# A change to a kernel

A Trainium2 kernel in Tile for eight cores. Each change is traced through the code before it is run; then its result is given, and at the end why.

## The inputs

From the reference program:

~~~python
kernel_name = 'mk_xattn_seq_d2_seqx_r4_41390c'
~~~

The reference program's inputs, by name, type and shape, before any split over the cores:

~~~text
x: bfloat16 [32, 128, 1024]
ctx_4096: bfloat16 [32, 128, 1024]
L0_xattn_Wq: bfloat16 [128, 128]
L0_xattn_bq: bfloat16 [128]
L0_xattn_Wk: bfloat16 [128, 128]
L0_xattn_bk: bfloat16 [128]
L0_xattn_Wv: bfloat16 [128, 128]
L0_xattn_bv: bfloat16 [128]
L0_xattn_Wo: bfloat16 [128, 128]
L0_xattn_bo: bfloat16 [128]
L0_xattn_gn_w: bfloat16 [128]
L0_xattn_gn_b: bfloat16 [128]
L1_xattn_Wq: bfloat16 [1024, 1024]
L1_xattn_Aq: bfloat16 [1024, 16]
L1_xattn_Bq: bfloat16 [16, 1024]
L1_xattn_Wk: bfloat16 [1024, 256]
L1_xattn_Ak: bfloat16 [1024, 16]
L1_xattn_Bk: bfloat16 [16, 256]
L1_xattn_Wv: bfloat16 [1024, 256]
L1_xattn_Av: bfloat16 [1024, 16]
L1_xattn_Bv: bfloat16 [16, 256]
L1_xattn_Wo: bfloat16 [1024, 1024]
L1_xattn_Ao: bfloat16 [1024, 16]
L1_xattn_Bo: bfloat16 [16, 1024]
~~~

## The kernel

This version passes the check below. Lines that stand in the diff are not repeated here, as marked.

~~~python
import math
import concourse.bass as bass
from concourse import mybir
from concourse.libnrt import (
    PhysicalAddress,
    get_dma_mask_from_physical,
    logical_to_physical_core_id,
)
BF = mybir.dt.bfloat16
F32 = mybir.dt.float32
ALU = mybir.AluOpType
ACT = mybir.ActivationFunctionType
AX = mybir.AxisListType
ENG = mybir.EngineType
NB = 4
C = 128
L = 1024
KC = 8
EPS = 1e-5
def input_shard_spec():
    eight = ("core_a", "core_b", "hbm")
    return {"x": (eight, None, None), "ctx_4096": (eight, None, None)}
def kernel(tc, ins, outs):
    nc = tc.nc
    out = outs[0]
    x_d, y_d = ins["x"], ins["ctx_4096"]
    i0 = lambda n: ins["L0_xattn_" + n]
    i1 = lambda n: ins["L1_xattn_" + n]
    col = lambda ap: ap[:].unsqueeze(1)
    from contextlib import ExitStack
    with ExitStack() as es:
        cst = es.enter_context(tc.tile_pool(name="cst", bufs=1))
        wts = es.enter_context(tc.tile_pool(name="wts", bufs=1))
# ... lines 34 to 42 stand in the diff
            nc.sync.dma_start(out=y[b][:], in_=y_d[b, :, :])
        w0 = {}
        for n in ("Wq", "Wk", "Wo", "Wv"):
            w0[n] = cst.tile([C, C], BF, name="l0" + n)
# ... lines 47 to 133 stand in the diff
        wT = cst.tile([128, 3, 128], BF, name="wT")
# ... lines 135 to 334 stand in the diff
            nc.vector.tensor_copy(out=ctxT[b][:], in_=pt2[:])
        SW = 512
        def o_proj(b, cc):
# ... lines 338 to 353 stand in the diff
                root = logical_to_physical_core_id(arm.logical - me, arm.node_id_4, trn_type="TRN2")
                if me == 0:
                    inc = sum(
                        bin(get_dma_mask_from_physical(
                            logical_to_physical_core_id(arm.logical + r, arm.node_id_4, trn_type="TRN2"), root)).count("1")
                        for r in range(1, 8))
                    if b == 0:
                        cc.wait_entry_barrier(synchronizes=[recv[b][:]])
                    cc.wait_inc(cc.sems[b], inc, acquire=[recv[b][:]])
                else:
                    pa = PhysicalAddress.from_phys(root, node_id=arm.node_id_4)
                    cc.remote_dma(recv[b][:, me - 1, :], ob[b][:], remote_sem=cc.sems[b],
                                  pid=pa.pnc, routing_id=pa.rid,
                                  dma_engine_mask=get_dma_mask_from_physical(arm.pa.phys, root))
            for arm in tc.SwitchCoreId([ENG.SP], n=SW):
                if arm.logical % 8 == 0:
                    nc.sync.dma_start(
                        out=out[:, :, :].rearrange("(r b) p h -> b p r h", b=NB)[b][:, 1:8, :],
                        in_=recv[b][:])
        with tc.collective(replica_groups=[list(range(8))], shared_outs=[t[:] for t in recv], sems=NB) as cc:
            q_proj(0)
            attn(0)
            q_proj(1)
            attn(1)
            o_proj(0, cc)
            attn(2)
            o_proj(1, cc)
            attn(3)
            o_proj(2, cc)
            o_proj(3, cc)
~~~

## The check

Each version is built for the chip and then run in the instruction-level simulator with its race detector on. The run must end, and the outputs must be finite and agree with the reference within bounds. A version can fail by a data race, a semaphore race, a deadlock, NaN or inf, wrong values, a read of memory that it has not written, or a refusal by the build. The simulator fills memory that was never written with NaN and refuses most reads of bytes that still belong to an earlier tile. Tile gives a tile its slot at its first write; tiles of one tag take their slots in the order in which the code first writes them, while other ready work may be reordered; a deadlock over slots is found when the kernel is built.

## Change 1, to the kernel above

~~~diff
--- before.py
+++ after.py
@@ -34,9 +34,17 @@
         big = es.enter_context(tc.tile_pool(name="big", bufs=1))
         wk2 = es.enter_context(tc.tile_pool(name="wk2", bufs=2))
         rcv = es.enter_context(tc.tile_pool(name="rcv", bufs=1))
+        drm = es.enter_context(tc.tile_pool(name="drm", bufs=1, space=bass.MemoryType.DRAM))
         psS = es.enter_context(tc.tile_pool(name="psS", bufs=2, space=bass.MemoryType.PSUM))
         psP = es.enter_context(tc.tile_pool(name="psP", bufs=2, space=bass.MemoryType.PSUM))
         psM = es.enter_context(tc.tile_pool(name="psM", bufs=2, space=bass.MemoryType.PSUM))
+        kp = lambda ap: ap[:, :].rearrange("(k p) n -> p k n", p=128)
+        SC0 = 1.0 / math.sqrt(128.0)
+        SC1 = 1.0 / math.sqrt(32.0)
+        idb = cst.tile([128, 128], BF, name="idb")
+        nc.gpsimd.memset(idb[:], 0.0)
+        nc.gpsimd.affine_select(out=idb[:], in_=idb[:], compare_op=ALU.not_equal, fill=1.0,
+                                base=0, pattern=[[-1, 128]], channel_multiplier=1)
         y = [big.tile([C, L], BF, name=f"y{b}") for b in range(NB)]
         x = [big.tile([C, L], BF, name=f"x{b}") for b in range(NB)]
         for b in range(NB):
@@ -47,87 +55,80 @@
             nc.scalar.dma_start(out=w0[n][:], in_=i0(n)[:, :])
         for b in range(NB):
             nc.scalar.dma_start(out=x[b][:], in_=x_d[b, :, :])
-        wk = wts.tile([128, KC, 256], BF, name="wk")
-        wv = wts.tile([128, KC, 256], BF, name="wv")
-        nc.sync.dma_start(out=wk[:], in_=i1("Wk")[:, :].rearrange("(k p) n -> p k n", p=128))
-        nc.sync.dma_start(out=wv[:], in_=i1("Wv")[:, :].rearrange("(k p) n -> p k n", p=128))
-        vb = cst.tile([C, 1], BF, name="vb_bv")
-        vbo = cst.tile([C, 1], BF, name="vb_bo")
-        vbq = cst.tile([1, C], BF, name="vb_bq")
-        vbk = cst.tile([1, C], BF, name="vb_bk")
-        vbq32 = cst.tile([33, C], BF, name="vb_bq32")
+        bk4 = cst.tile([4, C], BF, name="bk4")
+        bq36 = cst.tile([36, C], BF, name="bq36")
+        vb = cst.tile([C, 1], BF, name="vb")
+        vbo = cst.tile([C, 1], BF, name="vbo")
         vgw = cst.tile([C, 1], BF, name="vgw")
         vgb = cst.tile([C, 1], BF, name="vgb")
-        nc.gpsimd.dma_start(out=vbq[:], in_=i0("bq")[:].unsqueeze(0))
-        nc.gpsimd.dma_start(out=vbk[:], in_=i0("bk")[:].unsqueeze(0))
-        nc.gpsimd.dma_start(out=vbq32[32:33, :], in_=i0("bq")[:].unsqueeze(0))
-        nc.gpsimd.dma_start(out=vb[:], in_=col(i0("bv")))
-        nc.gpsimd.dma_start(out=vbo[:], in_=col(i0("bo")))
-        nc.gpsimd.dma_start(out=vgw[:], in_=col(i0("gn_w")))
-        nc.gpsimd.dma_start(out=vgb[:], in_=col(i0("gn_b")))
-        idb = cst.tile([128, 128], BF, name="idb")
-        nc.gpsimd.memset(idb[:], 0.0)
-        nc.gpsimd.affine_select(out=idb[:], in_=idb[:], compare_op=ALU.not_equal, fill=1.0,
-                                base=0, pattern=[[-1, 128]], channel_multiplier=1)
+        gwB = cst.tile([C, C], BF, name="gwB")
+        nc.gpsimd.dma_start(out=bk4[:], in_=i0("bk")[:].unsqueeze(0).to_broadcast([4, C]))
+        nc.gpsimd.dma_start(out=bq36[32:36, :], in_=i0("bq")[:].unsqueeze(0).to_broadcast([4, C]))
         msk = cst.tile([128, 8, 16], BF, name="msk")
         nc.gpsimd.memset(msk[:], 0.0)
         nc.gpsimd.affine_select(out=msk[:], in_=msk[:], compare_op=ALU.is_ge, fill=-1e30,
                                 base=0, pattern=[[-16, 8], [0, 16]], channel_multiplier=1)
         nc.gpsimd.affine_select(out=msk[:], in_=msk[:], compare_op=ALU.is_ge, fill=-1e30,
                                 base=15, pattern=[[16, 8], [0, 16]], channel_multiplier=-1)
-        sel = cst.tile([128, 8, 128], BF, name="sel")
-        nc.vector.memset(sel[:], 0.0)
-        for s in range(4):
-            nc.vector.tensor_copy(
-                out=sel[32 * s : 32 * s + 32, :, :],
-                in_=idb[32 * s : 32 * s + 32, 32 * s : 32 * s + 8].unsqueeze(2).to_broadcast([32, 8, 128]),
-            )
-        onesN = cst.tile([128, 128], F32, name="onesN")
-        nc.vector.memset(onesN[:], 1.0 / (C * L))
-        zer = cst.tile([128, 128], F32, name="zer")
-        nc.vector.memset(zer[:], 0.0)
-        nhalf = cst.tile([128, 1], F32, name="nhalf")
-        nc.vector.memset(nhalf[:], -0.5)
+        nc.gpsimd.dma_start(out=vb[:], in_=col(i0("bv")))
+        nc.gpsimd.dma_start(out=vbo[:], in_=col(i0("bo")))
+        nc.gpsimd.dma_start(out=vgw[:], in_=col(i0("gn_w")))
+        nc.gpsimd.dma_start(out=vgb[:], in_=col(i0("gn_b")))
+        nc.gpsimd.dma_start(out=gwB[:], in_=i0("gn_w")[:].unsqueeze(0).to_broadcast([C, C]))
         akv = cst.tile([128, KC, 32], BF, name="akv")
         aq = cst.tile([128, KC, 32], BF, name="aq")
-        ao = cst.tile([128, KC, 128], BF, name="ao")
+        ao = cst.tile([128, KC, 32], BF, name="ao")
         bkv = cst.tile([128, 512], BF, name="bkv")
         bq = cst.tile([128, 1024], BF, name="bq")
         bo = cst.tile([128, 1024], BF, name="bo")
-        nc.gpsimd.memset(aq[:], 0.0)
-        nc.gpsimd.memset(ao[:], 0.0)
-        nc.gpsimd.memset(bkv[:], 0.0)
-        nc.gpsimd.memset(bq[:], 0.0)
-        nc.gpsimd.memset(bo[:], 0.0)
-        kp = lambda ap: ap[:, :].rearrange("(k p) n -> p k n", p=128)
-        nc.gpsimd.dma_start(out=akv[:, :, 0:16], in_=kp(i1("Ak")))
-        nc.gpsimd.dma_start(out=akv[:, :, 16:32], in_=kp(i1("Av")))
+        yT = big.tile([128, KC, NB, 132], BF, name="yT")
+        xT = big.tile([128, KC, NB, 132], BF, name="xT", tag="xT")
+        S36 = cst.tile([128, 64], F32, name="S36")
+        l36 = cst.tile([36, 128], F32, name="l36")
+        r36 = cst.tile([36, NB, 128], F32, name="r36")
+        Lc = cst.tile([1, 36], BF, name="Lc")
+        nhalf = cst.tile([128, NB], F32, name="nhalf")
+        onesN = cst.tile([128, 128], F32, name="onesN")
+        onesB = cst.tile([128, 128], BF, name="onesB")
+        sel = cst.tile([128, 8, 128], BF, name="sel")
+        v = big.tile([128, NB, 8, 33], BF, name="v")
+        nm = [cst.tile([128, 4, 32], BF, name=f"nm{i}") for i in range(2)]
+        nc.vector.memset(yT[:, :, :, 128:129], 1.0)
+        nc.vector.memset(bkv[:], 0.0)
+        nc.vector.memset(S36[:], 0.0)
+        nc.vector.memset(l36[:], 0.0)
+        nc.vector.memset(r36[:], 0.0)
+        nc.vector.memset(Lc[:], float(L))
+        nc.vector.memset(xT[:, :, :, 128:129], 1.0)
+        nc.vector.memset(onesN[:], 1.0 / (C * L))
+        nc.vector.memset(onesB[:], 1.0)
+        nc.vector.memset(nhalf[:], -0.5)
+        nc.vector.memset(aq[:], 0.0)
+        nc.vector.memset(bq[:], 0.0)
+        nc.vector.memset(ao[:], 0.0)
+        nc.vector.memset(bo[:], 0.0)
+        nc.vector.memset(v[:, :, :, 32:33], 1.0)
+        for i in range(2):
+            nc.vector.memset(nm[i][:], 0.0)
+        nc.vector.memset(sel[:], 0.0)
+        wk = wts.tile([128, KC, 256], BF, name="wk")
+        wv = wts.tile([128, KC, 256], BF, name="wv")
+        nc.sync.dma_start(out=akv[:, :, 0:16], in_=kp(i1("Ak")))
+        nc.sync.dma_start(out=akv[:, :, 16:32], in_=kp(i1("Av")))
+        nc.sync.dma_start(out=wk[:], in_=kp(i1("Wk")))
         for s in range(4):
-            nc.gpsimd.dma_start(out=bkv[32 * s : 32 * s + 16, 0:256], in_=i1("Bk")[:, :])
-            nc.gpsimd.dma_start(out=bkv[32 * s + 16 : 32 * s + 32, 256:512], in_=i1("Bv")[:, :])
+            nc.sync.dma_start(out=bkv[32 * s : 32 * s + 16, 0:256], in_=i1("Bk")[:, :])
+            nc.sync.dma_start(out=bkv[32 * s + 16 : 32 * s + 32, 256:512], in_=i1("Bv")[:, :])
+        nc.sync.dma_start(out=wv[:], in_=kp(i1("Wv")))
+        wq = [wts.tile([128, 2, 1024], BF, name=f"wq{h}") for h in range(4)]
+        wo = [wts.tile([128, 2, 1024], BF, name=f"wo{h}") for h in range(4)]
+        ld = lambda t, n, h: nc.sync.dma_start(
+            out=t[h][:], in_=i1(n)[256 * h : 256 * h + 256, :].rearrange("(k p) n -> p k n", p=128))
+        for h in range(4):
+            ld(wq, "Wq", h)
         nc.gpsimd.dma_start(out=aq[:, :, 0:16], in_=kp(i1("Aq")))
         for s in range(4):
             nc.gpsimd.dma_start(out=bq[32 * s : 32 * s + 16, :], in_=i1("Bq")[:, :])
-        nc.gpsimd.dma_start(out=ao[:, :, 0:16], in_=kp(i1("Ao")))
-        nc.gpsimd.dma_start(out=bo[0:16, :], in_=i1("Bo")[:, :])
-        stage = lambda n: [wts.tile([128, 2, 1024], BF, name=f"{n}{h}", tag=f"stage{h}") for h in range(4)]
-        wqs = stage("wqs")
-        for h in range(4):
-            nc.sync.dma_start(out=wqs[h][:], in_=i1("Wq")[256 * h : 256 * h + 256, :].rearrange("(k p) n -> p k n", p=128))
-        wqp = wts.tile([128, KC, 2, 512], BF, name="wqp")
-        bqp = cst.tile([128, 2, 512], BF, name="bqp")
-        perm = lambda ap: ap.rearrange("p (g j d) -> p j g d", g=4, j=4, d=32)
-        unperm = lambda ap: ap.rearrange("p (j g d) -> p j g d", g=4, j=4, d=32)
-        for hh in range(2):
-            hs = slice(512 * hh, 512 * hh + 512)
-            nc.gpsimd.tensor_copy(out=unperm(bqp[:, hh, :]), in_=perm(bq[:, hs]))
-        for k in range(KC):
-            for hh in range(2):
-                hs = slice(512 * hh, 512 * hh + 512)
-                nc.gpsimd.tensor_copy(out=unperm(wqp[:, k, hh, :]), in_=perm(wqs[k // 2][:, k % 2, hs]))
-        wos = stage("wos")
-        for h in range(4):
-            nc.sync.dma_start(out=wos[h][:], in_=i1("Wo")[256 * h : 256 * h + 256, :].rearrange("(k p) n -> p k n", p=128))
         ptw = psM.tile([128, 3, 128], BF, name="ptw", tag="m")
         for i, n in enumerate(("Wq", "Wk", "Wo")):
             nc.tensor.transpose(ptw[:, i, :], w0[n][:], idb[:])
@@ -135,200 +136,246 @@
         nc.vector.tensor_copy(out=wT[:], in_=ptw[:])
         wqkf = cst.tile([128, 256], F32, name="wqkf")
         nc.scalar.copy(out=wqkf[:], in_=ptw[:, 0:2, :])
-        SC0 = 1.0 / math.sqrt(128.0)
-        R = [cst.tile([128, 128], F32, name=f"R{b}") for b in range(NB)]
-        Cc = [cst.tile([128, 128], F32, name=f"Cc{b}") for b in range(NB)]
-        bql = cst.tile([1, 128], F32, name="bql")
-        nc.vector.tensor_scalar(out=bql[:], in0=vbq[:], scalar1=float(L) * SC0, scalar2=None, op0=ALU.mult)
-        for b in range(NB):
-            nc.gpsimd.memset(R[b][:], 0.0)
-            nc.gpsimd.memset(Cc[b][:], 0.0)
-            nc.vector.tensor_copy(out=R[b][32:33, :], in_=vbq32[32:33, :])
-            nc.vector.tensor_copy(out=Cc[b][0:1, :], in_=vbk[:])
-        yT = big.tile([128, KC, NB * C], BF, name="yT")
-        x1T = big.tile([128, KC, NB * C], BF, name="x1T")
-        cv = cst.tile([128, NB], F32, name="cv")
-        st = cst.tile([128, NB, 2], F32, name="st")
-        o32 = [None] * NB
-        def l0_a(b):
-            s_col = wk2.tile([128, 1], F32, name="s_col")
-            junk = wk2.tile([128, L], BF, name="junk")
-            nc.scalar.activation(out=junk[:], in_=y[b][:], func=ACT.Copy, accum_out=s_col[:])
-            sb = wk2.tile([128, 128], F32, name="sb")
-            nc.scalar.activation(out=sb[:], in_=zer[:], func=ACT.Identity, bias=s_col[:])
+        d4 = lambda p0: idb[p0 : p0 + 4, p0 : p0 + 4].unsqueeze(2).to_broadcast([4, 4, 128])
+        nc.vector.tensor_tensor(out=r36[0:4, :, :], in0=bk4[:].unsqueeze(1).to_broadcast([4, 4, 128]),
+                                in1=d4(0), op=ALU.mult)
+        nc.vector.tensor_copy(out=l36[32:36, :], in_=bq36[32:36, :])
+        def flip(src, dst, b):
             pt = psM.tile([128, KC, 128], BF, name="pt", tag="m")
             for k in range(KC):
-                nc.tensor.transpose(pt[:, k, :], y[b][:, 128 * k : 128 * k + 128], idb[:])
-            nc.vector.tensor_copy(out=yT[:, :, 128 * b : 128 * b + 128], in_=pt[:])
-            pg = psP.tile([128, 512], F32, name="pg", tag="p")
-            for k in range(KC):
-                blk = yT[:, k, 128 * b : 128 * b + 128]
-                nc.tensor.matmul(pg[:, 0:128], lhsT=blk, rhs=blk, start=(k == 0), stop=(k == KC - 1))
-            g = wk2.tile([128, 128], BF, name="g")
-            nc.scalar.copy(out=g[:], in_=pg[:, 0:128])
-            pr = psM.tile([128, 256], F32, name="pr", tag="m")
-            nc.tensor.matmul(pr[:], lhsT=sb[:], rhs=wqkf[:], start=True, stop=True)
-            nc.vector.scalar_tensor_tensor(out=R[b][0:1, :], in0=pr[0:1, 0:128], scalar=SC0, in1=bql[:],
-                                           op0=ALU.mult, op1=ALU.add)
-            nc.scalar.mul(out=Cc[b][32:33, :], in_=pr[32:33, 128:256], mul=SC0)
-            p1 = psM.tile([128, 128], F32, name="p1", tag="m")
-            nc.tensor.matmul(p1[:], lhsT=g[:], rhs=wT[:, 1, :], start=True, stop=True)
-            t1 = wk2.tile([128, 128], BF, name="t1")
-            nc.scalar.mul(out=t1[:], in_=p1[:], mul=SC0)
-            ps = psM.tile([128, 128], F32, name="ps", tag="m")
-            nc.tensor.matmul(ps[:], lhsT=idb[:], rhs=msk[:], start=True, stop=False)
-            nc.tensor.matmul(ps[:], lhsT=R[b][:], rhs=Cc[b][:], start=False, stop=False)
-            nc.tensor.matmul(ps[:], lhsT=wT[:, 0, :], rhs=t1[:], start=False, stop=True)
-            nm0 = wk2.tile([128, 1], F32, name="nm0")
-            nc.vector.tensor_reduce(out=nm0[:], in_=ps[:], axis=AX.X, op=ALU.max, negate=True)
-            a_e = wk2.tile([128, 128], F32, name="a_e")
-            a_s = wk2.tile([128, 1], F32, name="a_s")
-            nc.scalar.activation(out=a_e[:], in_=ps[:], func=ACT.Exp, bias=nm0[:], accum_out=a_s[:])
-            a_r = wk2.tile([128, 1], F32, name="a_r")
-            nc.vector.reciprocal(out=a_r[:], in_=a_s[:])
-            a_n = wk2.tile([128, 128], BF, name="a_n")
-            nc.vector.tensor_scalar(out=a_n[:], in0=a_e[:], scalar1=a_r[:], scalar2=None, op0=ALU.mult)
-            pb = psM.tile([128, 128], F32, name="pb", tag="m")
-            nc.tensor.matmul(pb[:], lhsT=a_n[:], rhs=wT[:, 2, :], start=True, stop=True)
-            b1 = wk2.tile([128, 128], BF, name="b1")
-            nc.scalar.copy(out=b1[:], in_=pb[:])
-            pm = psM.tile([128, 132], F32, name="pm", tag="m")
-            nc.tensor.matmul(pm[:, 0:128], lhsT=w0["Wv"][:], rhs=b1[:], start=True, stop=True)
-            nc.tensor.matmul(pm[:, 128:129], lhsT=b1[:], rhs=vb[:], start=True, stop=True)
-            mt = wk2.tile([128, 128], BF, name="mt")
-            nc.scalar.copy(out=mt[:], in_=pm[:, 0:128])
-            nc.vector.tensor_tensor(out=cv[:, b : b + 1], in0=pm[:, 128:129], in1=vbo[:], op=ALU.add)
-            po = psS.tile([128, 1024], F32, name="po", tag="s")
+                nc.tensor.transpose(pt[:, k, :], src[b][:, 128 * k : 128 * k + 128], idb[:])
+            nc.vector.tensor_copy(out=dst[:, :, b, 0:128], in_=pt[:])
+        def gram(src, pg, b):
+            for k in range(KC):
+                nc.tensor.matmul(pg[:, b // 2, 132 * (b % 2) : 132 * (b % 2) + 129], lhsT=src[:, k, b, 0:128],
+                                 rhs=src[:, k, b, 0:129], start=(k == 0), stop=(k == KC - 1))
+        def parts(pg):
+            w = pg[:, :, 0:264].rearrange("p i (j n) -> p i j n", n=132)
+            return w[:, :, :, 0:128], w[:, :, :, 128:129]
+        four = lambda t: t[:].rearrange("p (i j) n -> p i j n", i=2)
+        pg = psS.tile([128, 2, 512], F32, name="pg", tag="s")
+        for b in range(NB):
+            flip(y, yT, b)
+            gram(yT, pg, b)
+        pgG, pgS = parts(pg)
+        nc.vector.tensor_copy(
+            out=S36[:].rearrange("p (r c) -> p r c", c=32)[:, :, 0:4].rearrange("p r (i j) -> p r i j", i=2),
+            in_=pgS.squeeze(3).unsqueeze(1).to_broadcast([128, 2, 2, 2]))
+        g = cst.tile([128, NB, 128], BF, name="g")
+        nc.scalar.copy(out=four(g), in_=pgG)
+        pr = psM.tile([128, 256], F32, name="pr", tag="m")
+        nc.tensor.matmul(pr[0:36, :], lhsT=S36[:, 0:36], rhs=wqkf[:], start=True, stop=False)
+        nc.tensor.matmul(pr[0:36, 128:256], lhsT=Lc[:], rhs=bk4[0:1, :], start=False, stop=True)
+        p1 = psM.tile([128, NB, 128], F32, name="p1", tag="m")
+        for b in range(NB):
+            nc.tensor.matmul(p1[:, b, :], lhsT=g[:, b, :], rhs=wT[:, 1, :], start=True, stop=True)
+        nc.vector.scalar_tensor_tensor(out=r36[32:36, :, :], in0=pr[32:36, 128:256].unsqueeze(1).to_broadcast([4, 4, 128]),
+                                       scalar=SC0, in1=d4(32), op0=ALU.mult, op1=ALU.mult)
+        nc.vector.tensor_scalar(out=l36[0:4, :], in0=pr[0:4, 0:128], scalar1=SC0, scalar2=None, op0=ALU.mult)
+        t1 = cst.tile([128, NB, 128], BF, name="t1")
+        nc.scalar.mul(out=t1[:], in_=p1[:], mul=SC0)
+        rep = lambda t: t.unsqueeze(1).to_broadcast([128, NB, 128])
+        ps = psM.tile([128, NB, 128], F32, name="ps", tag="m")
+        nc.tensor.matmul(ps[:], lhsT=idb[:], rhs=rep(msk[:].rearrange("p a b -> p (a b)")), start=True, stop=False)
+        nc.tensor.matmul(ps[:], lhsT=l36[:], rhs=r36[:], start=False, stop=False)
+        nc.tensor.matmul(ps[:], lhsT=wT[:, 0, :], rhs=t1[:], start=False, stop=True)
+        nm0 = cst.tile([128, NB], F32, name="nm0")
+        nc.vector.tensor_reduce(out=nm0[:], in_=ps[:], axis=AX.X, op=ALU.max, negate=True)
+        a_e = cst.tile([128, NB, 128], F32, name="a_e")
+        a_s = cst.tile([128, NB], F32, name="a_s")
+        for b in range(NB):
+            nc.scalar.activation(out=a_e[:, b, :], in_=ps[:, b, :], func=ACT.Exp, bias=nm0[:, b : b + 1],
+                                 accum_out=a_s[:, b : b + 1])
+        a_r = cst.tile([128, NB], F32, name="a_r")
+        nc.vector.reciprocal(out=a_r[:], in_=a_s[:])
+        a_n = cst.tile([128, NB, 128], BF, name="a_n")
+        nc.vector.tensor_tensor(out=a_n[:], in0=a_e[:], in1=a_r[:].unsqueeze(2).to_broadcast([128, NB, 128]), op=ALU.mult)
+        pb = psM.tile([128, NB, 128], F32, name="pb", tag="m")
+        for b in range(NB):
+            nc.tensor.matmul(pb[:, b, :], lhsT=a_n[:, b, :], rhs=wT[:, 2, :], start=True, stop=True)
+        b1 = cst.tile([128, NB, 128], BF, name="b1")
+        nc.scalar.copy(out=b1[:], in_=pb[:])
+        pm = psM.tile([128, NB, 128], F32, name="pm", tag="m")
+        nc.tensor.matmul(pm[:], lhsT=idb[:], rhs=rep(idb[:]), start=True, stop=False)
+        nc.tensor.matmul(pm[:], lhsT=w0["Wv"][:], rhs=b1[:], start=False, stop=True)
+        m32 = cst.tile([128, NB, 128], F32, name="m32")
+        nc.scalar.copy(out=m32[:], in_=pm[:])
+        pcv = psM.tile([128, NB], F32, name="pcv", tag="m")
+        for b in range(NB):
+            nc.tensor.matmul(pcv[:, b : b + 1], lhsT=b1[:, b, :], rhs=vb[:], start=True, stop=True)
+        cv2 = cst.tile([128, NB], F32, name="cv2")
+        nc.vector.tensor_tensor(out=cv2[:], in0=pcv[:], in1=vbo[:].to_broadcast([128, NB]), op=ALU.add)
+        pgx = psS.tile([128, 2, 512], F32, name="pgx", tag="s")
+        for b in range(NB):
+            flip(x, xT, b)
+            gram(xT, pgx, b)
+        pxG, pxS = parts(pgx)
+        gx = cst.tile([128, NB, 128], F32, name="gx")
+        nc.scalar.copy(out=four(gx), in_=pxG)
+        sx = cst.tile([128, NB], F32, name="sx")
+        nc.vector.tensor_copy(out=sx[:].rearrange("p (i j) -> p i j", i=2), in_=pxS.squeeze(3))
+        pu0 = psM.tile([128, NB], F32, name="pu0", tag="m")
+        for b in range(NB):
+            nc.tensor.matmul(pu0[:, b : b + 1], lhsT=m32[:, b, :], rhs=sx[:, b : b + 1], start=True, stop=True)
+        pz = psM.tile([128, NB, 128], F32, name="pz", tag="m")
+        for b in range(NB):
+            nc.tensor.matmul(pz[:, b, :], lhsT=gx[:, b, :], rhs=m32[:, b, :], start=True, stop=True)
+        st = cst.tile([128, 2, NB], F32, name="st")
+        sc = cst.tile([128, 2, NB], F32, name="sc")
+        wv2 = cst.tile([128, NB], F32, name="wv2")
+        zj = cst.tile([128, 128], F32, name="zj")
+        nc.vector.tensor_scalar(out=sc[:, 0, :], in0=cv2[:], scalar1=float(L), scalar2=None, op0=ALU.mult)
+        nc.vector.tensor_copy(out=st[:, 0, :], in_=pu0[:])
+        nc.vector.scalar_tensor_tensor(out=wv2[:], in0=st[:, 0, :], scalar=2.0, in1=sc[:, 0, :], op0=ALU.mult, op1=ALU.add)
+        nc.vector.tensor_tensor(out=sc[:, 1, :], in0=wv2[:], in1=cv2[:], op=ALU.mult)
+        for b in range(NB):
+            nc.vector.scalar_tensor_tensor(out=zj[:], in0=pz[:, b, :], scalar=1.0, in1=m32[:, b, :],
+                                           op0=ALU.mult, op1=ALU.mult, accum_out=st[:, 1, b : b + 1])
+        pn = psM.tile([128, 2, NB], F32, name="pn0", tag="m")
+        nc.tensor.matmul(pn[:], lhsT=onesN[:], rhs=sc[:], start=True, stop=False)
+        nc.tensor.matmul(pn[:], lhsT=onesN[:], rhs=st[:], start=False, stop=True)
+        mv = cst.tile([128, 2, NB], F32, name="mv")
+        nc.vector.tensor_copy(out=mv[:], in_=pn[:])
+        m2 = cst.tile([128, NB], F32, name="m2")
+        nc.vector.tensor_tensor(out=m2[:], in0=mv[:, 0, :], in1=mv[:, 0, :], op=ALU.mult)
+        ve = cst.tile([128, NB], F32, name="ve")
+        nc.vector.scalar_tensor_tensor(out=ve[:], in0=mv[:, 1, :], scalar=EPS, in1=m2[:], op0=ALU.add, op1=ALU.subtract)
+        rs = cst.tile([128, NB], F32, name="rs")
+        nc.gpsimd.tensor_tensor(out=rs[:], in0=ve[:], in1=nhalf[:], op=ALU.pow)
+        wp = cst.tile([128, NB, 128], BF, name="wp")
+        for b in range(NB):
+            nc.vector.scalar_tensor_tensor(out=wp[:, b, :], in0=m32[:, b, :], scalar=rs[:, b : b + 1], in1=gwB[:],
+                                           op0=ALU.mult, op1=ALU.mult)
+        dm = cst.tile([128, NB], F32, name="dm")
+        nc.vector.tensor_tensor(out=dm[:], in0=cv2[:], in1=mv[:, 0, :], op=ALU.subtract)
+        dr = cst.tile([128, NB], F32, name="dr")
+        nc.vector.tensor_tensor(out=dr[:], in0=dm[:], in1=rs[:], op=ALU.mult)
+        gbc = cst.tile([128, NB], F32, name="gbc")
+        nc.vector.tensor_tensor(out=dm[:], in0=dr[:], in1=vgw[:].to_broadcast([128, NB]), op=ALU.mult)
+        nc.vector.tensor_tensor(out=gbc[:], in0=dm[:], in1=vgb[:].to_broadcast([128, NB]), op=ALU.add)
+        dg = cst.tile([128, NB, 128], BF, name="dg")
+        for b in range(NB):
+            nc.vector.tensor_scalar(out=dg[:, b, :], in0=idb[:], scalar1=gbc[:, b : b + 1], scalar2=None, op0=ALU.mult)
+        x1T = big.tile([128, KC, NB, 128], BF, name="x1T", tag="xT")
+        for b in range(NB):
+            po = psS.tile([128, KC, 128], F32, name="po", tag="s")
             for h in range(2):
-                nc.tensor.matmul(po[:, 512 * h : 512 * h + 512], lhsT=mt[:],
-                                 rhs=x[b][:, 512 * h : 512 * h + 512], start=True, stop=True)
-            o32[b] = wk2.tile([128, L], F32, name="o32")
-            nc.vector.scalar_tensor_tensor(out=o32[b][:], in0=po[:], scalar=cv[:, b : b + 1], in1=x[b][:],
-                                           op0=ALU.add, op1=ALU.add, accum_out=st[:, b, 0:1])
-            nc.scalar.activation(out=junk[:], in_=o32[b][:], func=ACT.Square, accum_out=st[:, b, 1:2])
-            pn = psM.tile([128, 2], F32, name="pn", tag="m")
-            nc.tensor.matmul(pn[:], lhsT=onesN[:], rhs=st[:, b, :], start=True, stop=True)
-            mv = wk2.tile([128, 2], F32, name="mv")
-            nc.vector.tensor_copy(out=mv[:], in_=pn[:])
-            nv = wk2.tile([128, 1], F32, name="nv")
-            nc.vector.scalar_tensor_tensor(out=nv[:], in0=mv[:, 0:1], scalar=mv[:, 0:1], in1=mv[:, 1:2],
-                                           op0=ALU.mult, op1=ALU.subtract)
-            ve = wk2.tile([128, 1], F32, name="ve")
-            nc.vector.tensor_scalar(out=ve[:], in0=nv[:], scalar1=-1.0, scalar2=EPS, op0=ALU.mult, op1=ALU.add)
-            rs = wk2.tile([128, 1], F32, name="rs")
-            nc.gpsimd.tensor_tensor(out=rs[:], in0=ve[:], in1=nhalf[:], op=ALU.pow)
-            ga = wk2.tile([128, 1], F32, name="ga")
-            nc.vector.tensor_tensor(out=ga[:], in0=rs[:], in1=vgw[:], op=ALU.mult)
-            gb = wk2.tile([128, 1], F32, name="gb")
-            nc.vector.scalar_tensor_tensor(out=gb[:], in0=mv[:, 0:1], scalar=ga[:], in1=vgb[:],
-                                           op0=ALU.mult, op1=ALU.subtract)
-            nc.vector.tensor_scalar(out=x[b][:], in0=o32[b][:], scalar1=ga[:], scalar2=gb[:],
-                                    op0=ALU.mult, op1=ALU.subtract)
-            px = psM.tile([128, KC, 128], BF, name="px", tag="m")
-            for k in range(KC):
-                nc.tensor.transpose(px[:, k, :], x[b][:, 128 * k : 128 * k + 128], idb[:])
-            nc.vector.tensor_copy(out=x1T[:, :, 128 * b : 128 * b + 128], in_=px[:])
-        for b in range(NB):
-            l0_a(b)
-        kT = big.tile([128, 2, NB * C], BF, name="kT")
-        v = big.tile([128, NB, 8, 33], BF, name="v")
-        nc.vector.memset(v[:, :, :, 32:33], 1.0)
+                for k in range(4 * h, 4 * h + 4):
+                    nc.tensor.matmul(po[:, k, :], lhsT=x[b][:, 128 * k : 128 * k + 128], rhs=wp[:, b, :],
+                                     start=True, stop=False)
+                nc.tensor.matmul(po[:, 4 * h : 4 * h + 4, :], lhsT=onesB[:], rhs=rep(dg[:, b, :]), start=False, stop=True)
+            nc.scalar.copy(out=x1T[:, 0:4, b, :], in_=po[:, 0:4, :])
+            nc.vector.tensor_copy(out=x1T[:, 4:8, b, :], in_=po[:, 4:8, :])
+        kTr = big.tile([128, 2, NB * C], BF, name="kTr")
+        kT = big.tile([128, 8, NB * C], BF, name="kT")
+        kd = drm.tile([128, 2, NB * C], BF, name="kd")
         pu = psP.tile([128, 512], F32, name="pu", tag="p")
         for k in range(KC):
             s = k % 4
-            nc.tensor.matmul(pu[32 * s : 32 * s + 32, :], lhsT=akv[:, k, :], rhs=yT[:, k, :],
+            nc.tensor.matmul(pu[32 * s : 32 * s + 32, :], lhsT=akv[:, k, :], rhs=yT[:, k, :, 0:128],
                              start=(k < 4), stop=(k >= 4))
         ukv = cst.tile([128, 512], BF, name="ukv")
         nc.scalar.mul(out=ukv[:], in_=pu[:], mul=2.0)
         for hh in range(2):
             pk = psP.tile([128, 512], F32, name="pk", tag="p")
             for k in range(KC):
-                nc.tensor.matmul(pk[:], lhsT=wk[:, k, 128 * hh : 128 * hh + 128], rhs=yT[:, k, :],
+                nc.tensor.matmul(pk[:], lhsT=wk[:, k, 128 * hh : 128 * hh + 128], rhs=yT[:, k, :, 0:128],
                                  start=(k == 0), stop=False)
             nc.tensor.matmul(pk[:], lhsT=bkv[:, 128 * hh : 128 * hh + 128], rhs=ukv[:], start=False, stop=True)
-            nc.scalar.copy(out=kT[:, hh, :], in_=pk[:])
+            nc.scalar.copy(out=kTr[:, hh, :], in_=pk[:])
+            nc.sync.dma_start(out=kd[:, hh, :], in_=kTr[:, hh, :])
+            for s in range(4):
+                nc.sync.dma_start(out=kT[32 * s : 32 * s + 32, 4 * hh : 4 * hh + 4, :],
+                                  in_=kd[:, hh, :].rearrange("(g d) t -> d g t", d=32))
+        for h in range(4):
+            ld(wo, "Wo", h)
+        nc.gpsimd.dma_start(out=ao[:, :, 0:16], in_=kp(i1("Ao")))
+        for s in range(4):
+            nc.gpsimd.dma_start(out=bo[32 * s : 32 * s + 16, :], in_=i1("Bo")[:, :])
         for b in range(NB):
             pv = psP.tile([128, 512], F32, name="pv", tag="p")
             for k in range(KC):
-                nc.tensor.matmul(pv[:, 0:256], lhsT=yT[:, k, 128 * b : 128 * b + 128], rhs=wv[:, k, :],
+                nc.tensor.matmul(pv[:, 0:256], lhsT=yT[:, k, b, 0:128], rhs=wv[:, k, :],
                                  start=(k == 0), stop=False)
             nc.tensor.matmul(pv[:, 0:256], lhsT=ukv[:, 128 * b : 128 * b + 128], rhs=bkv[:, 256:512],
                              start=False, stop=True)
             nc.vector.tensor_copy(out=v[:, b, :, 0:32], in_=pv[:, 0:256].rearrange("p (g d) -> p g d", g=8))
+        for s in range(4):
+            nc.vector.tensor_copy(
+                out=sel[32 * s : 32 * s + 32, :, :],
+                in_=idb[32 * s : 32 * s + 32, 32 * s : 32 * s + 8].unsqueeze(2).to_broadcast([32, 8, 128]),
+            )
         qT = [[wk2.tile([128, 4, 2 * C], BF, name=f"qT{hh}") for hh in range(2)] for _ in range(2)]
         def q_proj(pr_):
-            t0 = 256 * pr_
+            xs = lambda k: x1T[:, k, 2 * pr_ : 2 * pr_ + 2, :]
             pu = psP.tile([128, 512], F32, name="puq", tag="p")
             for k in range(KC):
                 s = k % 4
-                nc.tensor.matmul(pu[32 * s : 32 * s + 32, 0:256], lhsT=aq[:, k, :], rhs=x1T[:, k, t0 : t0 + 256],
+                nc.tensor.matmul(pu[32 * s : 32 * s + 32, 0:256], lhsT=aq[:, k, :], rhs=xs(k),
                                  start=(k < 4), stop=(k >= 4))
             uq = wk2.tile([128, 256], BF, name="uq")
             nc.scalar.mul(out=uq[:], in_=pu[:, 0:256], mul=2.0)
             for hh in range(2):
                 for j in range(4):
+                    ns = slice(128 * (4 * hh + j), 128 * (4 * hh + j) + 128)
                     pq = psP.tile([128, 512], F32, name="pq", tag="p")
                     for k in range(KC):
-                        nc.tensor.matmul(pq[:, 0:256], lhsT=wqp[:, k, hh, 128 * j : 128 * j + 128], rhs=x1T[:, k, t0 : t0 + 256],
+                        nc.tensor.matmul(pq[:, 0:256], lhsT=wq[k // 2][:, k % 2, ns], rhs=xs(k),
                                          start=(k == 0), stop=False)
-                    nc.tensor.matmul(pq[:, 0:256], lhsT=bqp[:, hh, 128 * j : 128 * j + 128], rhs=uq[:], start=False, stop=True)
+                    nc.tensor.matmul(pq[:, 0:256], lhsT=bq[:, ns], rhs=uq[:], start=False, stop=True)
                     nc.scalar.copy(out=qT[pr_][hh][:, j, :], in_=pq[:, 0:256])
-        SC1 = 1.0 / math.sqrt(32.0)
-        nm = [cst.tile([128, 4, 32], BF, name=f"nm{i}") for i in range(2)]
-        for i in range(2):
-            nc.vector.memset(nm[i][:], 0.0)
         recv = [rcv.tile([128, 7, 1024], BF, name=f"recv{b}") for b in range(NB)]
         ob = [big.tile([128, 1024], BF, name=f"ob{b}") for b in range(NB)]
         ctxT = {}
         def attn(b):
             pr_, bo_ = b // 2, 128 * (b % 2)
-            t0 = 128 * b
+            ts = slice(128 * b, 128 * b + 128)
             nmb = nm[b % 2]
             for hh in range(2):
                 for half in range(2):
                     pn = psS.tile([128, 2, 4, 128], F32, name="pn", tag="s")
                     for j in range(4):
                         for s in range(2):
-                            g = 2 * half + s
-                            pp = slice(32 * g, 32 * g + 32)
+                            g_ = 2 * half + s
+                            pp = slice(32 * g_, 32 * g_ + 32)
                             nc.tensor.matmul(pn[:, s, j, :], lhsT=qT[pr_][hh][pp, j, bo_ : bo_ + 128],
-                                             rhs=kT[pp, hh, t0 : t0 + 128], start=True, stop=True)
+                                             rhs=kT[pp, 4 * hh + j, ts], start=True, stop=True)
                     nc.vector.tensor_reduce(out=nmb[:, 2 * half : 2 * half + 2, 4 * hh : 4 * hh + 4], in_=pn[:],
                                             axis=AX.X, op=ALU.max, negate=True)
             pt = psM.tile([128, 128], BF, name="pnt", tag="m")
             nc.tensor.transpose(pt[:], nmb[:].rearrange("p a b -> p (a b)"), idb[:])
             nmT = wk2.tile([128, 128], BF, name="nmT")
             nc.vector.tensor_copy(out=nmT[:], in_=pt[:])
-            cx = wk2.tile([128, 32, 32], BF, name="cx")
+            cx = wk2.tile([128, 8, 4, 32], BF, name="cx")
             for hh in range(2):
                 pT = wk2.tile([128, 4, 4, 128], BF, name="pT")
                 for half in range(2):
                     pst = psS.tile([128, 2, 4, 128], F32, name="pst", tag="s")
-                    for s in range(2):
-                        g = 2 * half + s
-                        pp = slice(32 * g, 32 * g + 32)
-                        nc.tensor.matmul(pst[:, s, :, :], lhsT=kT[pp, hh, t0 : t0 + 128],
-                                         rhs=qT[pr_][hh][pp, :, bo_ : bo_ + 128], start=True, stop=False)
                     for j in range(4):
                         for s in range(2):
-                            g = 2 * half + s
-                            pp = slice(32 * g, 32 * g + 32)
+                            g_ = 2 * half + s
+                            pp = slice(32 * g_, 32 * g_ + 32)
+                            nc.tensor.matmul(pst[:, s, j, :], lhsT=kT[pp, 4 * hh + j, ts],
+                                             rhs=qT[pr_][hh][pp, j, bo_ : bo_ + 128], start=True, stop=False)
+                    for j in range(4):
+                        for s in range(2):
+                            g_ = 2 * half + s
+                            pp = slice(32 * g_, 32 * g_ + 32)
                             nc.tensor.matmul(pst[:, s, j, :], lhsT=sel[pp, 4 * hh + j, :], rhs=nmT[pp, :],
-                                             start=False, stop=(j == 3))
+                                             start=False, stop=True)
                     nc.scalar.activation(out=pT[:, 2 * half : 2 * half + 2, :, :], in_=pst[:], func=ACT.Exp, scale=SC1)
-                    pc = psM.tile([128, 8, 33], F32, name="pc", tag="m")
+                    pc = psM.tile([128, 4, 2, 33], F32, name="pc", tag="m")
                     for s in range(2):
-                        g = 2 * half + s
                         for j in range(4):
-                            nc.tensor.matmul(pc[:, 4 * s + j, :], lhsT=pT[:, g, j, :], rhs=v[:, b, 4 * hh + g, :],
+                            nc.tensor.matmul(pc[:, j, s, :], lhsT=pT[:, 2 * half + s, j, :], rhs=v[:, b, 4 * hh + j, :],
                                              start=True, stop=True)
-                    rc = wk2.tile([128, 8, 1], F32, name="rc")
-                    nc.vector.reciprocal(out=rc[:], in_=pc[:, :, 32:33])
-                    h0 = 16 * hh + 8 * half
-                    nc.vector.tensor_tensor(out=cx[:, h0 : h0 + 8, :], in0=pc[:, :, 0:32],
-                                            in1=rc[:].to_broadcast([128, 8, 32]), op=ALU.mult)
+                    rc = wk2.tile([128, 4, 2, 1], F32, name="rc")
+                    nc.vector.reciprocal(out=rc[:], in_=pc[:, :, :, 32:33])
+                    nc.vector.tensor_tensor(out=cx[:, 4 * hh : 4 * hh + 4, 2 * half : 2 * half + 2, :],
+                                            in0=pc[:, :, :, 0:32],
+                                            in1=rc[:].to_broadcast([128, 4, 2, 32]), op=ALU.mult)
             pt2 = psM.tile([128, KC, 128], BF, name="pt2", tag="m")
-            cxf = cx[:].rearrange("p h d -> p (h d)")
+            cxf = cx[:].rearrange("p c s d -> p (c s d)")
             for k in range(KC):
                 nc.tensor.transpose(pt2[:, k, :], cxf[:, 128 * k : 128 * k + 128], idb[:])
             ctxT[b] = wk2.tile([128, KC, 128], BF, name="ctxT")
@@ -338,16 +385,19 @@
             ct = ctxT[b]
             pu = psM.tile([128, 128], F32, name="puo", tag="m")
             for k in range(KC):
-                nc.tensor.matmul(pu[:], lhsT=ao[:, k, :], rhs=ct[:, k, :], start=(k == 0), stop=(k == KC - 1))
+                s = k % 4
+                nc.tensor.matmul(pu[32 * s : 32 * s + 32, :], lhsT=ao[:, k, :], rhs=ct[:, k, :],
+                                 start=(k < 4), stop=(k >= 4))
             uo = wk2.tile([128, 128], BF, name="uo")
             nc.scalar.mul(out=uo[:], in_=pu[:], mul=2.0)
             for h in range(2):
                 hs = slice(512 * h, 512 * h + 512)
                 pf = psP.tile([128, 512], F32, name="pf", tag="p")
+                nc.tensor.matmul(pf[:], lhsT=wp[:, b, :], rhs=x[b][:, hs], start=True, stop=False)
                 for k in range(KC):
-                    nc.tensor.matmul(pf[:], lhsT=ct[:, k, :], rhs=wos[k // 2][:, k % 2, hs], start=(k == 0), stop=False)
+                    nc.tensor.matmul(pf[:], lhsT=ct[:, k, :], rhs=wo[k // 2][:, k % 2, hs], start=False, stop=False)
                 nc.tensor.matmul(pf[:], lhsT=uo[:], rhs=bo[:, hs], start=False, stop=True)
-                nc.vector.tensor_tensor(out=ob[b][:, hs], in0=pf[:], in1=x[b][:, hs], op=ALU.add)
+                nc.scalar.activation(out=ob[b][:, hs], in_=pf[:], func=ACT.Identity, bias=gbc[:, b : b + 1])
             nc.sync.dma_start(out=out[b, :, :], in_=ob[b][:])
             for arm in tc.SwitchCoreId([ENG.Pool], n=SW):
                 me = arm.logical % 8
~~~

### Trace

1. Hunks in diff order.
   - Pools: a DRAM pool `drm`; `idb` is built earlier.
   - Constants: `bk4`, `bq36` and `gwB` by broadcast DMA; `yT`/`xT` get a 132-wide last axis; `x1T` takes tag "xT"; `wq` and `wo` become eight resident tiles; permuted weights go.
   - Layer 0: batched over four b, with statistics from Gram matrices; PSUM tiles `pg`, `pgx`, `po` (tag "s"), others (tag "m").
   - K: `kTr`, through DRAM `kd`, into replicated `kT`.
   - `attn`: `kT[pp, 4 * hh + j, ts]`, per-j score matmuls in `pst`, new `pc` and `cx` layouts.
   - `o_proj`: quadrant-tiled `ao`; residual through `wp` and `gbc`.

2. Does it fit SBUF? Bytes per partition:
   - `big`: 16384 (x, y) + 8448 + 8448 + 2048 + 8192 + 2112 + 8192 = 53824.
   - `recv` 57344; `wts` 8192 + 32768 = 40960.
   - `wk2`: 2 × 13344 = 26688.
   - `cst`: about 31456.
   
   The sum is 210272 against about 208 KiB, so about 2,500 bytes remain. PSUM takes 2×2 + 2 + 2 = 8 banks.

3. Can slots lock? In "m" the first-write order begins `ptw`, four `pt`, `pr`, `p1`, `ps`, `pb`, `pm`, `pcv`, four `pt`, `pu0`, `pz`, `pn0`. `ps` needs the slot of `pr` or `p1`, and the readers of `pr` (`r36[32:36]`, `l36[0:4]`) need nothing later. `pn0` needs the slot of `pu0` or `pz`, and `pu0` is freed by `out=st[:, 0, :]`. `x1T` replaces `xT`, whose last reader is `gram(xT, pgx, 3)`; `po` reads `x[b]`. No cycle.

4. Gram groups. b=0 writes columns 0..128 of bank 0, b=1 columns 132..260, b=3 the same columns of bank 1. A start at b=1 clears bank 0's bits, but group b=0 has finished its eight matmuls by then in code order, and its data stay. `yT[:, :, :, 128:129]` is memset to 1.0, so column 128 is the row sum. Sound.

5. Rank terms. `S36` columns 0..3 and 32..35 hold the four sums; `pgS.squeeze(3).unsqueeze(1)` broadcasts to [128, 2, 2, 2], matching the output. `pr[0:36, :]` starts once over 256 columns; the `Lc` matmul then adds 1024·bk to columns 128..255. `l36` rows 0..3 meet `r36` bk·diagonal; rows 32..35 meet the scaled key sums. Rows 4..31 are memset to zero. `bq36[32:36]` is written by DMA before its read. `ps` has one start covering 512 columns, then two adds. Correct.

6. Statistics. `m32` is identity plus the old map, again with one start over the whole bank. `st[:, 1, b]` sums `pz*m32` along the free axis, and `onesN` adds the partitions, giving the trace; the cross terms `wv2*cv2` are 2·u0·cv + L·cv². Whether `accum_out` adds when `op1` is mult is not settled by the Trainium skill; the suspicion cannot be carried further. `wp` and `gbc` then express the group norm correctly.

7. `po`, the transposed x1. It is [128, 8, 128] fp32, 4 KiB, two banks; h=0 owns bank 0. The lines are
   `nc.tensor.matmul(po[:, k, :], lhsT=x[b][:, 128 * k : 128 * k + 128], rhs=wp[:, b, :], start=True, stop=False)`
   for k = 0..3, then `onesB` with `start=False` over `po[:, 4 * h : 4 * h + 4, :]`. Do all four partial products survive to be added to?
   - The Trainium skill's PSUM page states that a starting matmul clears the written-bits of the whole 2 KiB bank on the quadrants written, not merely of its own columns, and leaves the data.
   - k=0: bits set on columns 0..127.
   - k=1: the bank is cleared, bits set on 128..255 only.
   - k=2: only 256..383. k=3: only 384..511.
   - `onesB` with start=False: columns 384..511 add; columns 0..383 find clear bits and are overwritten with `gbc` alone.
   
   For h=1 the same happens in bank 1: k=4, 5, 6 lose x·wp and k=7 keeps it. So `x1T[:, k, b, :]` is the bare bias for six of eight k, in every b. The matmuls into one bank of `po` keep program order on PE, so no schedule avoids it. The values are finite.

8. `pst` in `attn`. Bank s receives four scores with `start=True, stop=False`, j = 0..3, and only afterwards four `sel` matmuls with `start=False`. After j=3, only columns 384..511 have bits. The `sel` matmul of j=0 overwrites its score with the negated maximum; j=1 and j=2 likewise; j=3 adds. The removed code used one start over `pst[:, s, :, :]`, all 512 columns, so each `sel` there found its bits set. Now three of four j give exp of a value constant over keys: uniform attention. The row sums from column 32 of `v` remain positive, so `reciprocal` stays finite for ordinary scores.

9. Do row tiles collide in those banks? Bank s in one `pst` or `pn` is written only by row group 2·half + s, and the next half takes another tile. `pn` groups start and stop each alone, so that tile is unaffected.

10. K replication. `kd[:, hh, :]` is written from `kTr` and read by four DMAs as [32, 4, 512], which matches `kT[32 * s : 32 * s + 32, 4 * hh : 4 * hh + 4, :]`. Both are tile accesses, so the dependency is tracked. Slot g is kv head 4hh+g, and query block 4hh+j uses `kT[.., 4hh+j, ..]` and `v[:, b, 4 * hh + j, :]`. The `cx` order (c, s, d) gives feature 128c + 32s + d. Consistent.

11. `o_proj`. Each quadrant s of `pu` starts at k=s and adds at k=s+4; clearing goes by quadrant, so they are independent. `pf` starts once on 512 columns with `wp`, and everything else adds. `gbc` and `ob` are fp32 bias and bf16 output in SBUF, legal for ScalarE. The residual is right here, so the damage enters through queries and softmax only.

12. Weighing. Ordering, slots, space and first writes show no earlier failure. The certain fault is step 7, repeated independently in step 8: sibling starts in one bank wipe the bits before the closing accumulation. It should yield finite but wrong attention outputs. Remaining doubt: how large the attention term is beside the residual and the bounds, and how the builder treats overlapping open groups. The forecast is wrong values.

Verdict before the run: it gives wrong values (chance of passing: 17 in 100).

### Result

The version deadlocked.

~~~text
concourse.bass_interp.DeadlockException: Deadlock detected!
Tile nm0_341 (needed by I-342, InstTensorReduce from kernel.py::183) is waiting for a slot of tag 'nm0' (without tag= or offset=, a tile's tag is its name) of pool 'cst' (bufs=1); all of that tag's slots are held by nm0_188.
If the tiles on a line above must be live at the same time, raise bufs= for their tag or give some of them another tag.
Core 0, ins I-345, InstActivation from kernel.py::187 deadlocked waiting for instruction I-342, InstTensorReduce from kernel.py::183 to complete in instruction I-345
Core 0, ins I-346, InstActivation from kernel.py::187 deadlocked waiting for instruction I-342, InstTensorReduce from kernel.py::183 to complete in instruction I-346
Core 0, ins I-346, InstActivation from kernel.py::187 deadlocked waiting for instruction I-345, InstActivation from kernel.py::187 to start in instruction I-346
Core 0, ins I-347, InstActivation from kernel.py::187 deadlocked waiting for instruction I-345, InstActivation from kernel.py::187 to start in instruction I-347
Core 0, ins I-348, InstActivation from kernel.py::187 deadlocked waiting for inst
~~~

## Trying a fix

The message says that `nm0_341`, written by the reduce I-342, waits for the one `nm0` slot of pool `cst`, held by `nm0_188`. Change 1 makes two such tiles: `nm[0]` through `name=f"nm{i}"`, whose memset comes first, and the layer 0 maximum, formerly in `wk2`. `nm[0]` is last used in `attn(2)`. That needs `qT`, `x1T`, `wp`, `m32`, `b1`, `a_n` and the Exp activations I-345 to I-348, which await I-342: a cycle. The text is cut at "for inst". The maximum gets its own tag; `nm[0]` must live long, so the short tile takes the new one. No other `cst` name printed repeats. The bank clearing of steps 7 and 8 would show next. `po` therefore takes its bias first, under one start, and `pst` finishes each pair before the next start.

~~~diff
--- before.py
+++ after.py
@@ -180,5 +180,5 @@
         nc.tensor.matmul(ps[:], lhsT=l36[:], rhs=r36[:], start=False, stop=False)
         nc.tensor.matmul(ps[:], lhsT=wT[:, 0, :], rhs=t1[:], start=False, stop=True)
-        nm0 = cst.tile([128, NB], F32, name="nm0")
+        nm0 = cst.tile([128, NB], F32, name="nm0", tag="nm0_l0")
         nc.vector.tensor_reduce(out=nm0[:], in_=ps[:], axis=AX.X, op=ALU.max, negate=True)
         a_e = cst.tile([128, NB, 128], F32, name="a_e")
@@ -261,8 +261,8 @@
             po = psS.tile([128, KC, 128], F32, name="po", tag="s")
             for h in range(2):
+                nc.tensor.matmul(po[:, 4 * h : 4 * h + 4, :], lhsT=onesB[:], rhs=rep(dg[:, b, :]), start=True, stop=False)
                 for k in range(4 * h, 4 * h + 4):
                     nc.tensor.matmul(po[:, k, :], lhsT=x[b][:, 128 * k : 128 * k + 128], rhs=wp[:, b, :],
-                                     start=True, stop=False)
-                nc.tensor.matmul(po[:, 4 * h : 4 * h + 4, :], lhsT=onesB[:], rhs=rep(dg[:, b, :]), start=False, stop=True)
+                                     start=False, stop=(k % 4 == 3))
             nc.scalar.copy(out=x1T[:, 0:4, b, :], in_=po[:, 0:4, :])
             nc.vector.tensor_copy(out=x1T[:, 4:8, b, :], in_=po[:, 4:8, :])
@@ -356,12 +356,8 @@
                             g_ = 2 * half + s
                             pp = slice(32 * g_, 32 * g_ + 32)
+                            nc.tensor.matmul(pst[:, s, j, :], lhsT=sel[pp, 4 * hh + j, :], rhs=nmT[pp, :],
+                                             start=True, stop=False)
                             nc.tensor.matmul(pst[:, s, j, :], lhsT=kT[pp, 4 * hh + j, ts],
-                                             rhs=qT[pr_][hh][pp, j, bo_ : bo_ + 128], start=True, stop=False)
-                    for j in range(4):
-                        for s in range(2):
-                            g_ = 2 * half + s
-                            pp = slice(32 * g_, 32 * g_ + 32)
-                            nc.tensor.matmul(pst[:, s, j, :], lhsT=sel[pp, 4 * hh + j, :], rhs=nmT[pp, :],
-                                             start=False, stop=True)
+                                             rhs=qT[pr_][hh][pp, j, bo_ : bo_ + 128], start=False, stop=True)
                     nc.scalar.activation(out=pT[:, 2 * half : 2 * half + 2, :, :], in_=pst[:], func=ACT.Exp, scale=SC1)
                     pc = psM.tile([128, 4, 2, 33], F32, name="pc", tag="m")
~~~

A separate tag lets I-342 write without waiting for `attn`. It costs 16 bytes per partition before padding, against the about 2,500 bytes that the trace leaves. Each `po` bank now has one start over 512 columns, and each `pst` pair adds before a sibling's start clears the bits. No tile lives longer than its use requires. What remains is an unseen fault in the new layouts or statistics, such as `accum_out` with a multiply or bf16 rounding; passing is more likely than not. Chance of passing: 77 in 100.

The patched version passed the check.

The run confirms that the patched lines build, end and agree within the bounds; it was not run on a chip. The separate tag cures the cycle. The `po` and `pst` edits were not tested alone. The forecast sets 16 bytes against the about 2,500 bytes that the trace leaves, but the 31456 of step 2 already counts that tile, padded to 32. With `sel` first, the `pst` scores now wait for `nmT`.

## Why change 1 failed

The deciding rule comes from the message: without `tag=` or `offset=`, a tile's tag is its name, and `cst` has `bufs=1`. A formatted name counts like any other. Before the change, separate pools kept the equal names apart, and the memset of `nm` stood after layer 0.

For the second fault, the Trainium skill's PSUM page gives the rule: a start clears the bits of the whole bank on the quadrants written, and a later matmul without start overwrites where the bit is clear. In the removed code, one start per bank protected `pst`.

On a chip. The build stops while the instructions are being ordered, so no program exists and nothing reaches a chip.

The trace in hindsight. Step 3 asked "Can slots lock?", examined only tag "m" and the pair `x1T`/`xT`, and answered "No cycle." It assumed that each untagged `cst` tile had a private slot. Sorting the names in `cst` and expanding `name=f"nm{i}"` would have shown the repeated name, with the early memset and the late use in `attn` both printed.

Step 2 made the same assumption. Its 31456 bytes for `cst` come out only if the padded statistics tile is counted beside `nm[0]`; with the shared slot `cst` is 31424 and the total 210240. Step 12's claim that slots show no earlier failure falls with step 3.

Steps 7 and 8 named a second fault, which the PSUM page supports for both `po` and `pst`. The failing build stopped before any simulation, and no run had the new tag alone, so the effect of that fault was never observed. The patched version does not have it.

To carry over. When a change adds, moves or renames a tile, or moves its first write, expand every formatted name in its pool and look for more tiles of one tag than that tag has `bufs`. If there are, check whether the last use of the tile that holds the slot depends on the later tile.
